# Conditioned transformer layers with attention, MLPs and experts over four sequences

A Trainium2 kernel in Tile, and a series of changes to it. Each change is traced through the code, then its result is given.

Python generators describe the stages of each batch, and `interleave` steps two streams of them, `STREAM_A` and `STREAM_M`, plus `conditioning`, against a model clock `clock[0]`. PE is under `tc.manual_schedule`, so matmuls and transposes run in the order in which `interleave` emits them; VectorE, ScalarE, GpSimd and the DMAs follow their data and slots. A stage yields either a cost or an `Until`, and among the stages that are due the one with the lowest `at` minus lead is stepped. Weights arrive through `Ring` loads into `wa` (two slots) and `wm` (four slots), `wm` being shared with the probabilities of stream M. Score tiles of both streams share two `two` slots in PSUM, stream A's probabilities have three `probs` slots, and `scored` keeps the two streams' `scores` calls apart.

## The inputs

The reference program's inputs, by name, type and shape:

~~~text
x: float32 [4, 512, 512]
cond_2048: float32 [4, 512]
pos_BxS: int32 [4, 512]
mask_1x1xSxS_ff0: float32 [1, 1, 512, 512]
L0_cond_W_ada: float32 [1024, 512]
L0_cond_b_ada: float32 [1024]
L0_cond_Wq: float32 [512, 512]
L0_cond_Wkd: float32 [128, 512]
L0_cond_Wku: float32 [128, 128]
L0_cond_Wvu: float32 [128, 128]
L0_cond_Wo: float32 [512, 512]
L1_cond_ln1_w: float32 [512]
L1_cond_ln1_tw: float32 [512, 512]
L1_cond_ln2_w: float32 [512]
L1_cond_ln2_tw: float32 [512, 512]
L1_cond_Wq: float32 [512, 512]
L1_cond_Wk: float32 [64, 512]
L1_cond_Wv: float32 [64, 512]
L1_cond_Wo: float32 [512, 512]
L1_cond_Wg: float32 [2048, 512]
L1_cond_Wu: float32 [2048, 512]
L1_cond_Wd: float32 [512, 2048]
L2_cond_Wqkv: float32 [1536, 512]
L2_cond_q_bias: float32 [512]
L2_cond_v_bias: float32 [512]
L2_cond_scale_mul_log: float32 [1, 16, 1, 1]
L2_cond_Wproj: float32 [512, 512]
L2_cond_bproj: float32 [512]
L2_cond_Wada: float32 [3072, 512]
L2_cond_bada: float32 [3072]
L2_cond_Wfc1: float32 [2048, 512]
L2_cond_bfc1: float32 [2048]
L2_cond_Wfc2: float32 [512, 2048]
L2_cond_bfc2: float32 [512]
L3_cond_W1: float32 [8, 64, 256]
L3_cond_b1: float32 [8, 256]
L3_cond_W2: float32 [8, 256, 64]
L3_cond_b2: float32 [8, 64]
L3_cond_emb_W: float32 [512, 1024]
L3_cond_emb_b: float32 [1024]
L3_cond_ln_g: float32 [512]
L3_cond_ln_b: float32 [512]
L3_cond_out_W: float32 [512, 512]
L3_cond_out_b: float32 [512]
~~~

## The kernel

This version passes the check below. Parts that the changes do not touch are left out, as marked.

~~~python
import math
from contextlib import ExitStack
import numpy as np
import concourse.bass as bass
import concourse.tile as tile
from concourse import mybir
from concourse.masks import make_identity
from concourse._compat import with_exitstack
F32 = mybir.dt.float32
I32 = mybir.dt.int32
AF = mybir.ActivationFunctionType
ALU = mybir.AluOpType
AX = mybir.AxisListType
PSUM = bass.MemoryType.PSUM
P = 128
B, S, C = 4, 512, 512
NT = S // P
NC = C // P
NEG = -1.0e30
LOWEST = -3.0e38
WIN = 192
MAGIC = 12582912.0
TWO_PI = 2.0 * math.pi
# ... lines 24 to 27 left out
UNITS = (
# ... lines 29 to 34 left out
)
def split(value: float, first_ulp: float, bits: int, n: int) -> list[float]:
    parts, ulp = [], first_ulp
    for _ in range(n):
        part = math.floor(value / ulp) * ulp
        parts.append(part)
        value -= part
        ulp /= 2.0**bits
    return [*parts, value]
class Ring:
    def __init__(self, load, pool, dram, tag, n, names):
        self.fetch, self.pool, self.dram, self.tag, self.n = load, pool, dram, tag, n
        self.names, self.tiles, self.taken = names, [], 0
    def load(self, upto):
        while len(self.tiles) < min(upto, len(self.names)):
            name = self.names[len(self.tiles)]
            t = self.pool.tile([P, NC, C], F32, tag=self.tag, name=f"{self.tag}_{len(self.tiles)}_{name}", bufs=self.n)
            self.fetch(t, self.dram[UNITS.index(name)].rearrange("(c p) n -> p c n", p=P))
            self.tiles.append(t)
    def take(self, *names):
        self.load(self.taken + max(self.n, len(names)))
        got = []
        for name in names:
            assert self.names[self.taken] == name, (name, self.names[self.taken])
            got.append(self.tiles[self.taken])
            self.taken += 1
        return got[0] if len(got) == 1 else got
A2_UNITS = ["q2", "k2", "v2", "proj2"]
A01_UNITS = ["q0", "o0", "q1", "o1"]
M1_UNITS = ["gate0", "up0", "gate1", "up1", "down0", "gate2", "up2", "down1", "gate3", "up3", "down2", "down3"]
M2_UNITS = ["fc1_0", "fc1_1", "fc2_0", "fc1_2", "fc2_1", "fc1_3", "fc2_2", "fc2_3", "exp", "out3"]
COND_UNITS = [
    ["ada0_s", "ada0_t"], ["tw1", "tw2"], ["ada2_s1", "ada2_s2"], ["ada2_t1", "ada2_t2"],
    ["ada2_g1", "ada2_g2"], ["emb_s", "emb_t"],
]
UNITS_OF = {"a01": A01_UNITS, "a2": A2_UNITS, "m1": M1_UNITS, "m2": M2_UNITS}
STREAM_A = [(0, "a01", 0), (2, "a2", 0), (3, "a2", 1), (4, "a01", 2), (5, "a01", 3), (6, "a2", 2), (7, "a2", 3), (8, "m2", 3)]
STREAM_M = [(0, "a01", 1), (1, "m1", 0), (2, "m1", 1), (3, "m2", 0), (4, "m2", 1), (5, "m1", 2), (6, "m1", 3), (7, "m2", 2)]
BEFORE = {"m1": "a01", "a2": "m1", "m2": "a2"}
WORK = {"a01": 157.8, "a2": 126.7, "m1": 166.5, "m2": 147.5}
NORM, COPY = 7.0, 1.1
SOFT0, SOFT1, SOFT2 = (4.2, 4.2), (4.8, 6.5), (5.0, 6.8)
PRODUCT = 0.858
AHEAD, AHEAD2 = 0.06, 0.16
@with_exitstack
def cond_seq_kernel(ctx: ExitStack, tc: tile.TileContext, a: dict, out: bass.AP):
    nc = tc.nc
    const = ctx.enter_context(tc.tile_pool(name="const", bufs=1))
    work = ctx.enter_context(tc.tile_pool(name="work", bufs=1))
    small = ctx.enter_context(tc.tile_pool(name="small", bufs=4))
    dram = ctx.enter_context(tc.tile_pool(name="dram", bufs=1, space=bass.MemoryType.DRAM))
    psS = ctx.enter_context(tc.tile_pool(name="psS", bufs=2, space=PSUM))
    psA = ctx.enter_context(tc.tile_pool(name="psA", bufs=2, space=PSUM))
    psM = ctx.enter_context(tc.tile_pool(name="psM", bufs=2, space=PSUM))
    uid = iter(range(1 << 30))
    clock = [0.0]
    def name(s):
        return f"{s}_{next(uid)}"
    def two_banks():
        return psS.tile([P, 2, 512], F32, tag="two", name=name("two"))
    def buf(tag, bufs=1, shape=(P, NC, C)):
        return work.tile(list(shape), F32, tag=tag, name=name(tag), bufs=bufs)
    def part_of(flat, at, shape):
        if len(flat.shape) == 3:
            flat = flat.rearrange("p c n -> p (c n)")
        v = flat[:, at : at + math.prod(shape)]
        if len(shape) == 2:
            v = v.rearrange("p (i n) -> p i n", n=shape[1])
        elif len(shape) == 3:
            v = v.rearrange("p (i j n) -> p i j n", j=shape[1], n=shape[2])
        return v
    def tiny(shape, tag):
        return small.tile(shape, F32, tag=tag, name=name(tag))
    latest = [None]
    def mm(*args, **kw):
        latest[0] = nc.tensor.matmul(*args, **kw)
    def tr(*args):
        latest[0] = nc.tensor.transpose(*args)
    def load(dst, src):
        dma = nc.sync.dma_start(out=dst, in_=src)
        if latest[0] is not None:
            tc.add_manual_dep(
                dma.ins, latest[0].ins.name,
                mybir.DependencyInfo(mybir.DependencyClass.Sync, mybir.DependencyReason.DATA), reason="load",
            )
    turn = [0]
    def evict(dst, src):
        turn[0] ^= 1
        if turn[0]:
            nc.scalar.copy(dst, src)
        else:
            nc.vector.tensor_copy(dst, src)
    class Until:
        def __init__(self, *times):
            self.times = times
        @property
        def time(self):
            return max(t() if callable(t) else t for t in self.times)
    class Side:
        def __init__(self, pools, tags, ring):
            self.pools, self.ring = pools, ring
            (self.n_tag, self.h_tag, self.row_tag), self.count, self.tight = tags, 0, False
            self.free = [0.0] * (2 * len(pools))
        def bank(self):
            pool = self.pools[self.count % len(self.pools)]
            self.count += 1
            return pool.tile([P, 512], F32, tag="bank", name=name("bank"))
        def at(self):
            return self.free[0]
        def used(self, cost):
            self.free = self.free[1:] + [clock[0] + cost + COPY]
            return cost
        def n(self):
            return buf(self.n_tag)
        def h(self):
            return buf(self.h_tag)
        def row(self, src):
            t = buf(self.row_tag, 2, (P, C))
            load(t, src.to_broadcast([P, C]))
            return t
    class AttentionSide(Side):
        def t1(self):
            return buf("t1", 2, (P, 512))
        def t2(self):
            return buf("t2", 1, (P, 512))
        def keys(self, k, v):
            return part_of(buf("kT"), 0, k), part_of(buf("v"), 0, v)
        def probs(self, width):
            if width <= 256:
                t = buf("probs", 3, (P, 2 * 512))
                return [part_of(t, 2 * width * i, (2, width)) for i in range(2)]
            return [part_of(buf("probs", 3, (P, 2 * 512)), 0, (2, width)) for _ in range(2)]
        def pT(self, n):
            return [buf("pT", 4, (P, 2 * 512)) for _ in range(n)]
        def some(self):
            return part_of(self.pT(1)[0], 0, (512,))
        def hid(self):
            return [part_of(t, 0, (2, 512)) for t in self.pT(2)]
        def pair(self):
            t = two_banks()
            return [t[:, 0, :], t[:, 1, :]]
    class OtherSide(Side):
        def t1(self):
            return buf("mt", 3, (P, 512))
        t2 = t1
        def keys(self, k, v):
            t = buf("x", 3)
            return part_of(t, 0, k), part_of(t, 1024, v)
        def probs(self, width):
            t = buf("wm", 4)
            return [part_of(t, 1024 * i, (2, width)) for i in range(2)]
        def pT(self, n):
            t = buf("hid", 2)
            return [part_of(t, 1024 * i, (1024,)) for i in range(n)]
        def some(self):
            return part_of(buf("hid", 2), 0, (512,))
        def hid(self):
            return [buf("hid", 2)]
        def pair(self):
            return [self.bank(), self.bank()]
    def units_of(stream, kinds):
        return sum((UNITS_OF[kind] for _, kind, _ in stream if kind in kinds), [])
    ringA = Ring(load, work, a["units"], "wa", 2, units_of(STREAM_A, ("a01", "a2", "m2")))
    ringM = Ring(load, work, a["units"], "wm", 4, units_of(STREAM_M, ("m1", "m2")))
    ringC = Ring(load, work, a["units"], "wm", 4, sum(COND_UNITS, []))
    sideA = AttentionSide([psA], ("nq", "h", "arow"), ringA)
    sideM = OtherSide([psM], ("mn", "mT", "mrow"), ringM)
    last = AttentionSide([psA], ("nq", "h", "arow"), ringA)
    xs = [None] * B
    def load_x(b):
        xs[b] = buf("x", 3)
        load(xs[b], a["x"][b].rearrange("(t p) c -> p t c", p=P))
    load_x(0)
    ringC.load(2)
    load_x(1)
    ringA.load(1)
    vec = const.tile([P, V_END], F32, name="vec")
    nc.gpsimd.dma_start(out=vec, in_=a["vecs"])
    cT = const.tile([P, NC, B], F32, name="cT")
    nc.gpsimd.dma_start(out=cT, in_=a["cond"].rearrange("p (c b) -> p c b", b=B))
    pos_i = const.tile([P, B * NT], I32, name="pos_i")
    nc.gpsimd.dma_start(out=pos_i, in_=a["pos"])
    freq = const.tile([P, 48], F32, name="freq")
    nc.gpsimd.dma_start(out=freq, in_=a["freq"].to_broadcast([P, 48]))
    wkv = const.tile([P, 2, P], F32, name="wkv")
    nc.gpsimd.dma_start(out=wkv, in_=a["wkuv"].rearrange("p (s n) -> p s n", n=P))
    def chunks(i):
        t = const.tile([P, NC], F32, name=name("chunks"))
        nc.gpsimd.dma_start(out=t, in_=a["rows"][i, :].rearrange("(c p) -> p c", p=P))
        return t
    vb, b2 = chunks(R_VB), chunks(R_B2)
    mul = const.tile([P, 16], F32, name="mul")
    nc.gpsimd.dma_start(out=mul, in_=a["mul"].to_broadcast([P, 16]))
    bias2 = const.tile([P, NT, 512], F32, name="bias2")
    nc.gpsimd.dma_start(out=bias2, in_=a["bias"].rearrange("(t p) k -> p t k", p=P))
    ident = const.tile([P, P], F32, name="ident")
    make_identity(nc, ident)
    neg_half = const.tile([P, 16], F32, name="neg_half")
    nc.gpsimd.memset(neg_half, -0.5)
    half_pi = const.tile([P, 1], F32, name="half_pi")
    nc.gpsimd.memset(half_pi, math.pi / 2)
    sT = const.tile([P, NC, B], F32, name="sT")
    nc.scalar.activation(sT, cT, AF.Silu)
    def trig(ang, k, e, sin, nsin, cos):
        r = ang
        def nearest(period):
            nc.vector.tensor_scalar(k, r, 1.0 / period, MAGIC, ALU.mult, ALU.add)
            nc.vector.tensor_scalar(k, k, -MAGIC, None, ALU.add)
        def less(part):
            nc.vector.scalar_tensor_tensor(r, k, -part, r, ALU.mult, ALU.add)
        far = TWO_PI * 2.0**17
# ... lines 246 to 262 left out
    def tables(label, n, half, tokens, freqs):
        scratch = buf("hid", 2)
        ang, k, e = (scratch[:, i, 0 : n * half] for i in range(3))
        nc.vector.tensor_tensor(
            ang.rearrange("p (t i) -> p t i", i=half),
            tokens.unsqueeze(2).to_broadcast([P, n, half]),
            freqs.unsqueeze(1).to_broadcast([P, n, half]),
            ALU.mult,
        )
        parts = [const.tile([P, n * half], F32, name=f"{label}_{i}") for i in range(3)]
        trig(ang, k, e, *parts)
        return [t.rearrange("p (t i) -> p t i", i=half) for t in parts]
    def rope(dst, src, table, i, heads, half, u1, u2):
        sin, nsin, cos = (x[:, i, :] for x in table)
        rot = [P, heads, half]
# ... lines 278 to 287 left out
        for d in dst:
            nc.gpsimd.tensor_tensor(d, u1, u2, ALU.add)
    def norm(n, src, eps, rms=False):
        mv = tiny([P, NT, 2], "mv")
        for t in range(NT):
            st = tiny([P, 6], "st")
            nc.vector.bn_stats(st, src[:, t, :])
            nc.vector.bn_aggr(mv[:, t, :], st)
        var = tiny([P, NT], "var")
        if rms:
            nc.vector.tensor_tensor(var, mv[:, :, 0], mv[:, :, 0], ALU.mult)
            nc.vector.scalar_tensor_tensor(var, var, eps, mv[:, :, 1], ALU.add, ALU.add)
        else:
            nc.vector.tensor_scalar(var, mv[:, :, 1], eps, None, ALU.add)
        rstd = tiny([P, NT], "rstd")
        nc.gpsimd.tensor_tensor(rstd, var, neg_half[:, 0:NT], ALU.pow)
        for t in range(NT):
            if rms:
                nc.vector.tensor_scalar(n[:, t, :], src[:, t, :], rstd[:, t : t + 1], None, ALU.mult)
            else:
                nc.vector.tensor_scalar(
                    n[:, t, :], src[:, t, :], mv[:, t, 0:1], rstd[:, t : t + 1], ALU.subtract, ALU.mult
                )
    def turned(side, n, hT, b, scale, shift=None):
        for c in range(NC):
            yield Until(side.at())
            p = side.bank()
            for t in range(NT):
                tr(p[:, t * P : (t + 1) * P], n[:, t, c * P : (c + 1) * P], ident)
            sc = scale[:, c, b : b + 1]
            if shift is None:
                if c % 2 == 0:
                    nc.scalar.activation(hT[:, c, :], p, AF.Identity, scale=sc)
                else:
                    nc.vector.tensor_scalar(hT[:, c, :], p, sc, None, ALU.mult)
            else:
                sh = shift[:, c, b : b + 1]
                if c % 2 == 0:
                    nc.scalar.activation(hT[:, c, :], p, AF.Identity, bias=sh, scale=sc)
                else:
                    nc.vector.tensor_scalar(hT[:, c, :], p, sc, sh, ALU.mult, ALU.add)
            yield side.used(0.45)
        yield Until(clock[0] + COPY)
    def heads_T(side, dst, t, src, ready):
        yield Until(side.at(), ready)
        p = side.bank()
        for c in range(NC):
            tr(p[:, c * P : (c + 1) * P], src[:, c * P : (c + 1) * P], ident)
        evict(dst[:, :, t * P : (t + 1) * P], p.rearrange("p (c q) -> p c q", q=P))
        yield side.used(0.45)
    def product(side, left, right, n=NC):
        yield Until(side.at())
        p = side.bank()
        for i in range(n):
            mm(p, lhsT=left(i), rhs=right(i), start=i == 0, stop=i == n - 1)
            if i < n - 1:
                yield PRODUCT
        return p
    def by_token(side, t, hT, unit):
        return product(side, lambda i: hT[:, i, t * P : (t + 1) * P], lambda i: unit[:, i, :])
    def soften(p, s, mx, width, scale):
        total, inv = tiny([P, 2], "total"), tiny([P, 2], "inv")
        for j in range(2):
            nc.scalar.activation(
                p[:, j, 0:width], s[:, j, 0:width], AF.Exp,
                bias=mx[:, j : j + 1], scale=scale, accum_out=total[:, j : j + 1],
            )
        nc.vector.reciprocal(inv, total)
        for j in range(2):
            nc.gpsimd.tensor_scalar(
                p[:, j, 0:width], p[:, j, 0:width], inv[:, j : j + 1], 1.0, ALU.mult, ALU.mult
            )
    def maxima(p, s, bias, width, scale):
        mx = tiny([P, 2], "mx")
        for j in range(2):
            nc.vector.tensor_tensor_reduce(
                out=p[:, j, 0:width], in0=s[:, j, 0:width], in1=bias, scale=scale, scalar=LOWEST,
                op0=ALU.add, op1=ALU.max, accum_out=mx[:, j : j + 1],
            )
        neg = tiny([P, 2], "neg")
        nc.vector.tensor_scalar(neg, mx, -1.0, None, ALU.mult)
        return neg
    scored = [0.0, 0.0]
    def attention(side, units, scores, back, values, soft, work):
        def ahead(u):
            p = scores(u)
            end = clock[0] + work[0]
            scored[0] = end + soft[1] - 2.2
            return p, [end + s for s in soft]
        yield Until(lambda: max(scored))
        p, late = ahead(units[0]), []
        yield work[0]
        for i, u in enumerate(units):
            cost, more = 0.0, i + 1 < len(units)
            when = [0.0]
            if len(late) == 2:
                when += [side.at(), late[0][2]]
            if more:
                when.append(lambda: max(scored))
            yield Until(*when)
            if len(late) == 2:
                values(*late.pop(0)[:2])
                cost += side.used(work[1])
            nxt = ahead(units[i + 1]) if more else None
            if side.tight:
                scored[1] = math.inf if more else 0.0
            yield cost + (work[0] if more else 0.0)
            pT = yield from back(u, *p)
            if side.tight:
                scored[1] = 0.0
            late.append((u, pT, clock[0] + 0.45 + COPY + 0.5))
            p = nxt
        for u, pT, ready in late:
            yield Until(side.at(), ready)
            values(u, pT)
            yield side.used(work[1])
        yield Until(clock[0] + COPY)
    def turn_full(side):
        def back(u, p, ready):
            pTs = [part_of(t, 0, (2, NT, P)) for t in side.pT(2)]
            for i in range(2):
                for j in range(2):
                    yield Until(side.at(), ready[i])
                    k = side.bank()
                    for at in range(NT):
                        tr(k[:, at * P : (at + 1) * P], p[i][:, j, at * P : (at + 1) * P], ident)
                    evict(pTs[i][:, j, :, :], k.rearrange("p (i q) -> p i q", q=P))
                    yield side.used(0.45)
            return pTs
        return back
    def project_out(side, ctxT, unit, finish):
        for t in range(NT):
            finish(t, (yield from by_token(side, t, ctxT, unit)))
            yield side.used(PRODUCT)
    def onto(b):
        def finish(t, ps):
            nc.vector.tensor_tensor(xs[b][:, t, :], xs[b][:, t, :], ps, ALU.add)
        return finish
    shared = {}
    def unit_for(b, which):
        if b == 1:
            return shared[which]
        if which in ("wkd", "wkv1"):
            t = buf("wk", 1, (P, NC, P))
            load(t, a[which].rearrange("(c p) n -> p c n", p=P))
        else:
            t = ringA.take(which)
        shared[which] = t
        return t
    mask = const.tile([P, WIN + NT + 1], F32, name="mask")
# ... lines 438 to 447 left out
    tok_i = const.tile([P, NT], I32, name="tok_i")
    nc.gpsimd.iota(tok_i, pattern=[[P, NT]], base=0, channel_multiplier=1)
    tok = const.tile([P, NT], F32, name="tok")
# ... lines 451 to 453 left out
    def keys_of(t):
        return (t * P - 64, WIN, 2 * t - 1) if t else (0, P, 0)
    def quarter(g):
        return slice(32 * g, 32 * g + 32)
    def attention0(b, side):
# ... lines 459 to 539 left out
        def blocks(qt):
            first, near, seen = keys_of(qt)
            return [(0, P), (P, near + seen - P)] if seen else [(0, P)]
        def back(u, p, ready):
            pT = part_of(side.pT(1)[0], 0, (2, 512))
            for i, (at, n) in enumerate(blocks(u[1])):
                yield Until(side.at(), ready[1])
                ps = side.bank()
                for g in range(4):
                    tr(ps[0:n, g * P : (g + 1) * P], p[g // 2][:, g % 2, at : at + n], ident)
                evict(pT[0:n, i, :], ps[0:n, :])
                yield side.used(0.45)
            return pT
        def values(u, pT):
            c, qt = u
            o, bl = side.bank(), blocks(qt)
            for i, (at, n) in enumerate(bl):
                for g in range(4):
                    mm(
                        o[quarter(g), 0:P], lhsT=v[0:n, qt, i, quarter(g)],
                        rhs=pT[0:n, i, g * P : (g + 1) * P], start=i == 0, stop=i == len(bl) - 1,
                    )
            evict(ctxT[:, c, qt * P : (qt + 1) * P], o[:, 0:P])
# ... lines 563 to 565 left out
    def attention1(b, side):
        n, wkv1 = side.n(), unit_for(b, "wkv1")
        norm(n, xs[b], 1e-6, rms=True)
        yield Until(clock[0] + NORM)
        hT = side.h()
        yield from turned(side, n, hT, b, coefs["n1"])
        yield Until(side.at())
        kv = side.bank()
        for t in range(NT):
            for i in range(NC):
                mm(
                    kv[:, t * P : (t + 1) * P], lhsT=hT[:, i, t * P : (t + 1) * P], rhs=wkv1[:, i, :],
                    start=i == 0, stop=i == NC - 1,
                )
        yield side.used(3.43)
        kT, v = side.keys((512,), (NT, 64))
        kvv = kv.rearrange("p (t n) -> p t n", n=P)
        nc.scalar.copy(v, kvv[:, :, 64:128])
        k2 = side.some()
        k2v = k2.rearrange("p (t d n) -> p t d n", d=2, n=64)
        u1, u2 = side.t1(), side.t2()
        for t in range(NT):
            part = slice(t * 64, (t + 1) * 64)
            rope(
                [k2v[:, t, 0, :], k2v[:, t, 1, :]], kvv[:, t, 0:64], tabs["1"], b * NT + t, 1, 32,
                u1[:, part], u2[:, part],
            )
        qT = side.n()
# ... lines 594 to 596 left out
            rope([q], (yield from by_token(side, t, hT, unit)), tabs["1"], b * NT + t, 8, 32, q, side.t2())
            yield side.used(PRODUCT)
            if late:
                yield from heads_T(side, qT, *late)
            late = (t, q, clock[0] + 4.0)
        yield Until(side.at())
        ps = side.bank()
        for t in range(NT):
            part = slice(t * P, (t + 1) * P)
            tr(ps[:, part], k2[:, part], ident)
        evict(kT, ps)
        yield side.used(0.45)
        yield from heads_T(side, qT, *late)
        yield Until(clock[0] + COPY)
        ctxT = side.h()
        def half(j):
            return slice(64 * j, 64 * j + 64)
        def scores(u):
            c2, qt = u
            p = side.probs(512)
            for i in range(2):
                s = two_banks()
                for j in range(2):
                    mm(
                        s[:, j, :], lhsT=qT[half(j), 2 * c2 + i, qt * P : (qt + 1) * P], rhs=kT[half(j), :],
                        start=True, stop=True,
                    )
                raw, neg = tiny([P, 2], "mx"), tiny([P, 2], "neg")
                nc.vector.tensor_reduce(raw, s, axis=AX.X, op=ALU.max)
                nc.vector.tensor_scalar(neg, raw, -0.125, None, ALU.mult)
                soften(p[i], s, neg, 512, 0.125)
            return p
        def values(u, pT):
            c2, qt = u
            o = side.bank().rearrange("p (i q) -> p i q", q=P)
            for i in range(2):
                for at in range(NT):
                    for j in range(2):
                        mm(
                            o[half(j), i, :], lhsT=v[:, at, :], rhs=pT[i][:, j, at, :],
                            start=at == 0, stop=at == NT - 1,
                        )
            evict(ctxT[:, 2 * c2 : 2 * c2 + 2, qt * P : (qt + 1) * P], o[:, 0:2, :])
        units = [(c2, qt) for c2 in range(2) for qt in range(NT)]
        side.tight = side is sideA
        yield from attention(side, units, scores, turn_full(side), values, SOFT1, (2.2, 1.9))
        side.tight = False
        yield from project_out(side, ctxT, unit_for(b, "o1"), onto(b))
    def groups(up, down):
        hid = yield from up(0)
        for g in range(4):
            ahead = (yield from up(g + 1)) if g < 3 else None
            yield from down(g, hid)
            hid = ahead
    def mlp1(b, side):
        n = side.n()
        norm(n, xs[b], 1e-6, rms=True)
        yield 0
        hT = side.h()
        yield from turned(side, n, hT, b, coefs["n2"])
        def up(g):
            gate, upper = side.ring.take(f"gate{g}", f"up{g}")
            (hid,) = side.hid()
            for f in range(4):
                part = slice(f * P, (f + 1) * P)
                pg = yield from product(side, lambda i: gate[:, i, part], lambda i: hT[:, i, :])
                t = side.t1()
                nc.scalar.activation(t, pg, AF.Tanh, scale=0.5)
# ... lines 665 to 670 left out
        def down(g, hid):
            unit = side.ring.take(f"down{g}")
            for t in range(NT):
                ps = yield from by_token(side, t, hid, unit)
                nc.vector.tensor_tensor(xs[b][:, t, :], xs[b][:, t, :], ps, ALU.add)
                yield side.used(PRODUCT)
# ... lines 677 to 679 left out
    gates = dram.tile([2, B, C], F32, name="gates")
    def attention2(b, side):
# ... lines 682 to 689 left out
        for which, dst in (("q2", qT), ("k2", kT)):
            unit = side.ring.take(which)
            for t in range(NT):
                ps = yield from by_token(side, t, hT, unit)
                q, sq = side.t1(), side.t2()
                if which == "q2":
                    nc.vector.tensor_tensor(q, ps, qb, ALU.add)
                else:
                    nc.vector.tensor_copy(q, ps)
                nc.scalar.activation(sq, q, AF.Square)
                ss, inv = tiny([P, 16], "ss"), tiny([P, 16], "inv16")
                nc.vector.tensor_reduce(ss, sq.rearrange("p (h d) -> p h d", d=32), axis=AX.X, op=ALU.add)
                nc.vector.tensor_scalar(ss, ss, 1e-24, None, ALU.max)
                nc.gpsimd.tensor_tensor(inv, ss, neg_half, ALU.pow)
                if which == "q2":
# ... lines 705 to 713 left out
            evict(v[:, t, :], (yield from by_token(side, t, hT, unit)))
            yield side.used(PRODUCT)
            if t == 1:
                yield from heads_T(side, *late)
        ctxT = side.h()
        def scores(u):
            c, qt = u
            s = [two_banks() for _ in range(2)]
            for g in range(4):
                mm(
                    s[g // 2][:, g % 2, :], lhsT=qT[quarter(g), c, qt * P : (qt + 1) * P],
                    rhs=kT[quarter(g), c, :], start=True, stop=True,
                )
            p = side.probs(512)
            for q, sc in zip(p, s):
                soften(q, q, maxima(q, sc, bias2[:, qt, :], 512, 1.0), 512, 1.0)
            return p
        def values(u, pT):
            c, qt = u
            o = side.bank()
            for at in range(NT):
                for g in range(4):
                    mm(
                        o[quarter(g), 0:P], lhsT=v[:, at, c * P + 32 * g : c * P + 32 * g + 32],
                        rhs=pT[g // 2][:, g % 2, at, :], start=at == 0, stop=at == NT - 1,
                    )
            nc.vector.tensor_scalar(ctxT[:, c, qt * P : (qt + 1) * P], o[:, 0:P], vb[:, c : c + 1], None, ALU.add)
        units = [(c, qt) for c in range(NC) for qt in range(NT)]
        yield from attention(side, units, scores, turn_full(side), values, SOFT2, (1.2, 1.1))
        pb, gate = side.row(a["rows"][R_PROJ : R_PROJ + 1, :]), side.row(gates[0, b : b + 1, :])
        def finish(t, ps):
            u = side.t1()
            nc.vector.tensor_tensor(u, ps, pb, ALU.add)
            nc.gpsimd.tensor_tensor(u, u, gate, ALU.mult)
            nc.gpsimd.tensor_tensor(xs[b][:, t, :], xs[b][:, t, :], u, ALU.add)
        yield from project_out(side, ctxT, side.ring.take("proj2"), finish)
    def mlp2(b, side):
        n = side.n()
        norm(n, xs[b], 1e-6)
        fb, gate = side.row(a["rows"][R_FC2 : R_FC2 + 1, :]), side.row(gates[1, b : b + 1, :])
        yield 0
        hT = side.h()
        yield from turned(side, n, hT, b, coefs["s2"], coefs["h2"])
        def up(g):
            unit, hid = side.ring.take(f"fc1_{g}"), side.hid()
            per = 4 // len(hid)
            for f in range(4):
                ps = yield from product(side, lambda i: unit[:, i, f * P : (f + 1) * P], lambda i: hT[:, i, :])
                at = V_FC1 + 4 * g + f
                h = hid[f // per]
                nc.vector.tensor_scalar(h[:, f % per, :], ps, vec[:, at : at + 1], None, ALU.add)
                if f % per == per - 1:
                    nc.scalar.activation(h, h, AF.Gelu_apprx_tanh)
                yield side.used(PRODUCT)
            return hid, clock[0] + 5.0
# ... lines 769 to 784 left out
    def experts(b, side):
# ... lines 786 to 796 left out
        def first(p):
            hid = side.hid()
            per = 4 // len(hid)
            def at(j, f):
                return hid[2 * j // per][:, (2 * j + f) % per, :]
# ... lines 802 to 819 left out
            return at, clock[0] + 4.5
        def second(p, at, ready):
            yield Until(side.at(), ready)
            ps = side.bank()
# ... lines 824 to 832 left out
            return yT, clock[0] + COPY
        def third(p, yT, ready):
            yield Until(side.at(), ready)
            ps = side.bank()
            for t in range(NT):
                tr(ps[:, t * P : (t + 1) * P], yT[:, t * P : (t + 1) * P], ident)
            evict(y[:, :, p * P : (p + 1) * P], ps.rearrange("p (t n) -> p t n", n=P))
            yield side.used(0.45)
# ... lines 841 to 861 left out
    def col(i):
        return vec[:, i : i + NC].unsqueeze(2).to_broadcast([P, NC, B])
    def coef(label):
        coefs[label] = const.tile([P, NC, B], F32, name=f"coef_{label}")
        return coefs[label]
    def conditioning(side):
        def products(names, cond, biases=()):
            units = ringC.take(*names)
            yield Until(side.at())
            ps, rows = side.bank(), buf("arow", 2, (P, 512))
            nc.gpsimd.memset(rows, 0.0)
            for i in range(NC):
                for j, u in enumerate(units):
                    mm(
                        ps[32 * j : 32 * j + B, :], lhsT=cond[:, i, :], rhs=u[:, i, :], start=i == 0, stop=i == NC - 1
                    )
            for j in range(len(units)):
                at = slice(32 * j, 32 * j + B)
                if j < len(biases):
                    nc.vector.tensor_tensor(rows[at, :], ps[at, :], biases[j], ALU.add)
                    nc.sync.dma_start(out=gates[j], in_=rows[at, :])
                else:
                    evict(rows[at, :], ps[at, :])
            yield side.used(3.5)
            if biases:
                return None
            yield Until(side.at(), clock[0] + 2.0)
            ps = side.bank()
            for c in range(NC):
                tr(ps[:, c * P : (c + 1) * P], rows[:, c * P : (c + 1) * P], ident)
            side.used(0.45)
            v = ps.rearrange("p (c n) -> p c n", n=P)
            return [v[:, :, 32 * j : 32 * j + B] for j in range(len(units))]
        def one_plus(label, v, bias):
            nc.vector.scalar_tensor_tensor(coef(label), v, 1.0, col(bias), ALU.add, ALU.add)
        def plus(label, v, bias):
            nc.vector.tensor_tensor(coef(label), v, col(bias), ALU.add)
        s, t = yield from products(COND_UNITS[0], cT)
        one_plus("s0", s, V_ADA_S)
        plus("t0", t, V_ADA_T)
        yield 0.45
        yield Until(30.0)
        posf = const.tile([P, B * NT], F32, name="posf")
        nc.vector.tensor_copy(posf, pos_i)
        tabs["1"] = tables("tab1", B * NT, 32, posf, freq[:, 0:32])
        got = yield from products(COND_UNITS[1], cT)
        for label, v, gain in zip(("n1", "n2"), got, (V_LN1, V_LN2)):
            nc.vector.scalar_tensor_tensor(coef(label), v, 1.0, col(gain), ALU.add, ALU.mult)
        yield 0.45
        yield Until(24.0)
        s1, s2 = yield from products(COND_UNITS[2], sT)
        one_plus("s1", s1, V_S1)
        one_plus("s2", s2, V_S2)
        yield 0.45
        yield Until(36.0)
# ... lines 917 to 922 left out
        for j, r in enumerate((R_G1, R_G2)):
            at = slice(32 * j, 32 * j + B)
            nc.sync.dma_start(out=t[at, :], in_=a["rows"][r : r + 1, :].to_broadcast([B, C]))
            biases.append(t[at, :])
        yield from products(COND_UNITS[4], sT, biases)
        yield Until(60.0)
# ... lines 929 to 935 left out
        yield 0.45
        ringM.load(2)
    def a01(b, side):
        yield from attention0(b, side)
        yield from attention1(b, side)
    def m2(b, side):
        yield from mlp2(b, side)
        yield from experts(b, side)
    stages = {"a01": a01, "a2": attention2, "m1": mlp1, "m2": m2}
    ended = {}
    class Stage:
        def __init__(self, place, kind, b, side):
            self.place, self.kind, self.b = place, kind, b
            self.steps, self.done, self.wait = stages[kind](b, side), 0.0, Until(0.0)
            self.step()
            self.wait = Until(ended.get((BEFORE.get(kind), b), -NORM) + NORM)
        def step(self):
            got = next(self.steps, None)
            if isinstance(got, Until):
                self.wait = got
            elif got is not None:
                self.wait, self.done = Until(0.0), self.done + got
                clock[0] += got
            return got is not None
        @property
        def until(self):
            return self.wait.time
        @property
        def at(self):
            return self.place + self.done / WORK[self.kind]
    class Stream:
        def __init__(self, places, side):
            self.places, self.side, self.now, self.ahead = list(places), side, None, None
        def begin(self):
            if self.ahead is None and self.places and (self.now is None or self.now.kind == "m1"):
                place, kind, b = self.places[0]
                if kind in BEFORE and (BEFORE[kind], b) not in ended:
                    return
                if (kind, b) == ("m1", 1):
                    load_x(2)
                self.places.pop(0)
                self.ahead = Stage(place, kind, b, last if (kind, b) == ("m2", 3) else self.side)
            if self.now is None:
                self.now, self.ahead = self.ahead, None
        def step(self):
            if not self.now.step():
                ended[self.now.kind, self.now.b] = clock[0]
                if (self.now.kind, self.now.b) == ("m2", 0):
                    load_x(3)
                self.now = None
    def interleave():
        cond = conditioning(sideM)
        cond_until = Until(0.0)
        for _ in range(4):
            next(cond)
        streams = [Stream(STREAM_A, sideA), Stream(STREAM_M, sideM)]
        while True:
            for s in streams:
                s.begin()
            if cond and cond_until.time <= clock[0]:
                got = next(cond, None)
                if got is None:
                    cond = None
                elif isinstance(got, Until):
                    cond_until = got
                else:
                    clock[0] += got
                continue
            if not streams[1].now and len(last.pools) == 1:
                last.pools, last.free = [psA, psM], last.free + [0.0, 0.0]
            live = [s for s in streams if s.now]
            if not live:
                break
            ready = [s for s in live if s.now.until <= clock[0]]
            if ready:
                lead = {streams[0]: AHEAD2 if streams[1].now and streams[1].now.kind == "m2" else AHEAD}
                min(ready, key=lambda s: s.now.at - lead.get(s, 0.0)).step()
            else:
                clock[0] = min([s.now.until for s in live] + ([cond_until.time] if cond else []))
    with tc.manual_schedule(engines={mybir.EngineType.PE}):
        interleave()
def kernel(**inputs):
    import concourse.bacc as bacc
    from concourse.bass_utils import run_bass_kernel_spmd
    n = {k: np.asarray(v) for k, v in inputs.items()}
    def t(name):
        return n[name].T
    def cols(v):
        return v.reshape(-1, P).T
# ... lines 1025 to 1031 left out
    for i, x in enumerate(("g1", "g2", "s1", "s2", "t1", "t2")):
        units[f"ada2_{x}"] = ada2[:, i * C : (i + 1) * C]
    for i, x in enumerate(("q2", "k2", "v2")):
        units[x] = t("L2_cond_Wqkv")[:, i * C : (i + 1) * C]
    units["proj2"] = t("L2_cond_Wproj")
    for g in range(4):
        part = slice(g * C, (g + 1) * C)
        units[f"gate{g}"], units[f"up{g}"] = t("L1_cond_Wg")[:, part], t("L1_cond_Wu")[:, part]
        units[f"down{g}"] = t("L1_cond_Wd")[part]
        units[f"fc1_{g}"], units[f"fc2_{g}"] = t("L2_cond_Wfc1")[:, part], t("L2_cond_Wfc2")[part]
    units["emb_s"], units["emb_t"] = emb[:, :C], emb[:, C:]
# ... lines 1043 to 1052 left out
    def inverse(dim):
        powers = (10000.0 ** (np.arange(0, dim, 2) / dim)).astype(np.float32)
        return np.float32(1.0) / powers
# ... lines 1056 to 1071 left out
    aps = {
        k: nc.dram_tensor(f"in_{k}", v.shape, mybir.dt.from_np(v.dtype), kind="ExternalInput").ap()
        for k, v in arrays.items()
    }
    out = nc.dram_tensor("out_0", (B, S, C), F32, kind="ExternalOutput").ap()
# ... lines 1077 to 1081 left out
~~~

## The check

Each version is built for the chip and then run in the instruction-level simulator with its race detector on. The run must end, and the outputs must be finite and agree with the reference within bounds. A version can fail by a data race (a PSUM bank conflict among them), a semaphore race, a deadlock, NaN or inf, wrong values, a read of memory that it has not written, or a refusal by the build. The simulator fills memory that was never written with NaN and refuses most reads of bytes that still belong to an earlier tile. Tile gives a tile its slot at its first write; tiles of one tag take their slots in the order in which the code first writes them, while other ready work may be reordered; a deadlock over slots is found when the kernel is built.

## Change 1, to the kernel above

~~~diff
--- before.py
+++ after.py
@@ -900,7 +900,6 @@
         one_plus("s0", s, V_ADA_S)
         plus("t0", t, V_ADA_T)
         yield 0.45
-        yield Until(30.0)
         posf = const.tile([P, B * NT], F32, name="posf")
         nc.vector.tensor_copy(posf, pos_i)
         tabs["1"] = tables("tab1", B * NT, 32, posf, freq[:, 0:32])
~~~

The change removes `yield Until(30.0)` from `conditioning`, so `posf`, `tables` and the next `products` call are emitted without waiting for the model clock to reach 30. Two things are to be checked: whether every `wm` tile shared by `ringC` and `sideM.probs` gets its slot from matmuls earlier in PE order, and whether the `hid` scratch of `tables` is released before later `hid` tiles need it.

`ringC` and `sideM.probs` share four `wm` slots. The four `next(cond)` calls emit the matmuls of `COND_UNITS[0]` before any stage exists, with units 0 to 3 loaded. `ringC.take` for `tw1` and `tw2` then loads two more units, into the slots those matmuls free. The moved product reads only `tw1` and `tw2`, already loaded, and `cond` is stepped ahead of the streams once `Until(side.at())` is due. After each product at most two ring tiles stay unread. `attention` keeps two units alive, since `scores` of unit i + 1 precedes `back` of unit i, and a unit on `sideM` is one `wm` tile. That is 2 + 2 = 4 slots, so no tile waits on a later matmul.

`tables` takes one of two `hid` slots for `ang`, `k` and `e` and returns only `parts`, three `const` tiles, so no stage reads the scratch afterwards. Its inputs are `posf`, a VectorE copy of `pos_i`, and `freq`; both come from DMAs without PE. The scratch is therefore released whatever PE is waiting for, and `tabs["1"]` and `coefs["n1"]` exist before `attention1` reads them.

Verdict: it passes the check.

Result: the version passed the check.

## Change 2, to the kernel above

~~~diff
--- before.py
+++ after.py
@@ -954,7 +954,7 @@
             if isinstance(got, Until):
                 self.wait = got
             elif got is not None:
-                self.wait, self.done = Until(0.0), self.done + got
+                self.done += got
                 clock[0] += got
             return got is not None
         @property
~~~

The change stops `Stage.step` from resetting `self.wait` after a cost is yielded, so the last `Until` stays in force until another replaces it. Two things are to be checked: whether a retained `Until(lambda: max(scored))` comes due for the stage that itself set `scored[1]` to `math.inf`, and whether the resulting PE order releases each `two`, `probs` and `pT` slot before its next tile is needed.

After `yield cost + (work[0] if more else 0.0)` the stage still waits on its previous `Until(*when)`, which holds `lambda: max(scored)`. In `attention1` on `sideA`, `scored[1]` is inf by then, and only the same stage writes 0.0 back, after `back`. Stream M stops at its own `max(scored)`. Once `cond` is finished, `clock[0]` becomes inf, everything is due, and `at` minus lead alone chooses.

A's lead is 0.06 × 157.8 = 9.5. Counted from the first wait of `attention`, A through `scores(units[3])` has spent 4 × 2.2 + 8 × 0.45 + 1.9 = 14.3, and M at most 2.2. M's `scores` is emitted next, before A's `back` for `units[2]`.

`units[2]` holds two `probs` slots and `units[3]` the third, so A's second `Exp` has no destination and keeps one `two` slot. M's first score tile keeps the other: its `Exp` first-writes a `total` tile, which must follow A's unwritten one. M's second tile finds no `two` slot, and PE stops in front of the transposes that would free `probs`. The kernel deadlocks.

Verdict: it deadlocks.

Result: the version deadlocked.

~~~text
DeadlockException: Deadlock detected!
Tile probs_723_2931 (needed by I-2955, InstActivation from kernel.py::351) is waiting for a slot of tag 'probs' of pool 'work' (bufs=3); all of that tag's slots are held by probs_692_2827, probs_693_2828, probs_722_2930.
Tile two_740_2975 (needed by I-2976, InstMatmult from kernel.py::110) is waiting for a slot of tag 'two' of pool 'psS' (bufs=2); all of that tag's slots are held by two_729_2946, two_735_2961.
If the tiles on a line above must be live at the same time, raise bufs= for their tag or give some of them another tag.
  line 1077, in kernel: with tile.TileContext(nc) as tc:
~~~

## Change 3, on top of change 1

~~~diff
--- before.py
+++ after.py
@@ -75,7 +75,7 @@
 NORM, COPY = 7.0, 1.1
 SOFT0, SOFT1, SOFT2 = (4.2, 4.2), (4.8, 6.5), (5.0, 6.8)
 PRODUCT = 0.858
-AHEAD, AHEAD2 = 0.06, 0.16
+AHEAD = 0.06
 @with_exitstack
 def cond_seq_kernel(ctx: ExitStack, tc: tile.TileContext, a: dict, out: bass.AP):
     nc = tc.nc
@@ -374,7 +374,7 @@
             end = clock[0] + work[0]
             scored[0] = end + soft[1] - 2.2
             return p, [end + s for s in soft]
-        yield Until(lambda: max(scored))
+        yield Until(lambda: scored[0])
         p, late = ahead(units[0]), []
         yield work[0]
         for i, u in enumerate(units):
@@ -383,7 +383,7 @@
             if len(late) == 2:
                 when += [side.at(), late[0][2]]
             if more:
-                when.append(lambda: max(scored))
+                when.append(lambda: scored[0])
             yield Until(*when)
             if len(late) == 2:
                 values(*late.pop(0)[:2])
@@ -903,6 +903,7 @@
         posf = const.tile([P, B * NT], F32, name="posf")
         nc.vector.tensor_copy(posf, pos_i)
         tabs["1"] = tables("tab1", B * NT, 32, posf, freq[:, 0:32])
+        yield Until(12.0)
         got = yield from products(COND_UNITS[1], cT)
         for label, v, gain in zip(("n1", "n2"), got, (V_LN1, V_LN2)):
             nc.vector.scalar_tensor_tensor(coef(label), v, 1.0, col(gain), ALU.add, ALU.mult)
@@ -953,7 +954,7 @@
             if isinstance(got, Until):
                 self.wait = got
             elif got is not None:
-                self.wait, self.done = Until(0.0), self.done + got
+                self.done += got
                 clock[0] += got
             return got is not None
         @property
@@ -963,15 +964,15 @@
         def at(self):
             return self.place + self.done / WORK[self.kind]
     class Stream:
-        def __init__(self, places, side):
-            self.places, self.side, self.now, self.ahead = list(places), side, None, None
+        def __init__(self, places, side, lead):
+            self.places, self.side, self.lead, self.now, self.ahead = list(places), side, lead, None, None
         def begin(self):
             if self.ahead is None and self.places and (self.now is None or self.now.kind == "m1"):
                 place, kind, b = self.places[0]
                 if kind in BEFORE and (BEFORE[kind], b) not in ended:
                     return
-                if (kind, b) == ("m1", 1):
-                    load_x(2)
+                if kind == "a01" and b > 1:
+                    load_x(b)
                 self.places.pop(0)
                 self.ahead = Stage(place, kind, b, last if (kind, b) == ("m2", 3) else self.side)
             if self.now is None:
@@ -979,15 +980,13 @@
         def step(self):
             if not self.now.step():
                 ended[self.now.kind, self.now.b] = clock[0]
-                if (self.now.kind, self.now.b) == ("m2", 0):
-                    load_x(3)
                 self.now = None
     def interleave():
         cond = conditioning(sideM)
         cond_until = Until(0.0)
         for _ in range(4):
             next(cond)
-        streams = [Stream(STREAM_A, sideA), Stream(STREAM_M, sideM)]
+        streams = [Stream(STREAM_A, sideA, AHEAD), Stream(STREAM_M, sideM, 0.0)]
         while True:
             for s in streams:
                 s.begin()
@@ -1007,8 +1006,7 @@
                 break
             ready = [s for s in live if s.now.until <= clock[0]]
             if ready:
-                lead = {streams[0]: AHEAD2 if streams[1].now and streams[1].now.kind == "m2" else AHEAD}
-                min(ready, key=lambda s: s.now.at - lead.get(s, 0.0)).step()
+                min(ready, key=lambda s: s.now.at - s.lead).step()
             else:
                 clock[0] = min([s.now.until for s in live] + ([cond_until.time] if cond else []))
     with tc.manual_schedule(engines={mybir.EngineType.PE}):
~~~

The change retains a stage's last `Until`, makes attention wait on `scored[0]` alone, fixes each stream's lead, adds `Until(12.0)`, and calls `load_x` for later batches when `a01` begins. Two things are to be checked: whether the work releasing the `x` slot for `xs[3]` precedes in PE order the transposes that need it, and whether retained waits and `scored[0]` keep `two` tiles free of circular waits.

`a2` of batch 1 begins only after `("m1", 1)` has ended, when stream M has `m2` of batch 0 next, with keys 3 to 4. Stream A must then emit all of `a01` for batch 2, with keys 3.94 to 4.94, before `load_x(3)`. The work that frees `xs[0]` therefore comes first in PE order, and this place holds.

In `attention1`, `scores` at clock T sets `scored[0]` to T + 2.2 + 6.5 − 2.2 = T + 6.5. The retained `Until` keeps A out of `back` until that moment, when M's wait on the same number also falls due; `scored[1]` is no longer read. After `scores(units[3])` A has spent 14.3 since its first wait in `attention`, which less a lead of 0.06 × 157.8 = 9.5 is 4.8. M has at most 2.2 and emits `scores` first.

Three `probs` slots hold `units[2]` twice and `units[3]` once, so A's second `Exp` waits and keeps a `two` slot. M's first tile keeps the other, its `total` being ordered behind A's. M's second tile has no slot, and PE never reaches A's `back`.

Verdict: it deadlocks.

Result: the version deadlocked.

~~~text
DeadlockException: Deadlock detected!
Tile probs_723_2931 (needed by I-2955, InstActivation from kernel.py::351) is waiting for a slot of tag 'probs' of pool 'work' (bufs=3); all of that tag's slots are held by probs_691_2826, probs_692_2827, probs_722_2930.
Tile two_740_2975 (needed by I-2976, InstMatmult from kernel.py::110) is waiting for a slot of tag 'two' of pool 'psS' (bufs=2); all of that tag's slots are held by two_729_2946, two_735_2961.
If the tiles on a line above must be live at the same time, raise bufs= for their tag or give some of them another tag.
  line 1074, in kernel: with tile.TileContext(nc) as tc:
~~~

## Change 4, on top of change 1

~~~diff
--- before.py
+++ after.py
@@ -75,7 +75,7 @@
 NORM, COPY = 7.0, 1.1
 SOFT0, SOFT1, SOFT2 = (4.2, 4.2), (4.8, 6.5), (5.0, 6.8)
 PRODUCT = 0.858
-AHEAD, AHEAD2 = 0.06, 0.16
+AHEAD = 0.06
 @with_exitstack
 def cond_seq_kernel(ctx: ExitStack, tc: tile.TileContext, a: dict, out: bass.AP):
     nc = tc.nc
@@ -903,6 +903,7 @@
         posf = const.tile([P, B * NT], F32, name="posf")
         nc.vector.tensor_copy(posf, pos_i)
         tabs["1"] = tables("tab1", B * NT, 32, posf, freq[:, 0:32])
+        yield Until(12.0)
         got = yield from products(COND_UNITS[1], cT)
         for label, v, gain in zip(("n1", "n2"), got, (V_LN1, V_LN2)):
             nc.vector.scalar_tensor_tensor(coef(label), v, 1.0, col(gain), ALU.add, ALU.mult)
@@ -963,15 +964,15 @@
         def at(self):
             return self.place + self.done / WORK[self.kind]
     class Stream:
-        def __init__(self, places, side):
-            self.places, self.side, self.now, self.ahead = list(places), side, None, None
+        def __init__(self, places, side, lead):
+            self.places, self.side, self.lead, self.now, self.ahead = list(places), side, lead, None, None
         def begin(self):
             if self.ahead is None and self.places and (self.now is None or self.now.kind == "m1"):
                 place, kind, b = self.places[0]
                 if kind in BEFORE and (BEFORE[kind], b) not in ended:
                     return
-                if (kind, b) == ("m1", 1):
-                    load_x(2)
+                if kind == "a01" and b > 1:
+                    load_x(b)
                 self.places.pop(0)
                 self.ahead = Stage(place, kind, b, last if (kind, b) == ("m2", 3) else self.side)
             if self.now is None:
@@ -979,15 +980,13 @@
         def step(self):
             if not self.now.step():
                 ended[self.now.kind, self.now.b] = clock[0]
-                if (self.now.kind, self.now.b) == ("m2", 0):
-                    load_x(3)
                 self.now = None
     def interleave():
         cond = conditioning(sideM)
         cond_until = Until(0.0)
         for _ in range(4):
             next(cond)
-        streams = [Stream(STREAM_A, sideA), Stream(STREAM_M, sideM)]
+        streams = [Stream(STREAM_A, sideA, AHEAD), Stream(STREAM_M, sideM, 0.0)]
         while True:
             for s in streams:
                 s.begin()
@@ -1007,8 +1006,7 @@
                 break
             ready = [s for s in live if s.now.until <= clock[0]]
             if ready:
-                lead = {streams[0]: AHEAD2 if streams[1].now and streams[1].now.kind == "m2" else AHEAD}
-                min(ready, key=lambda s: s.now.at - lead.get(s, 0.0)).step()
+                min(ready, key=lambda s: s.now.at - s.lead).step()
             else:
                 clock[0] = min([s.now.until for s in live] + ([cond_until.time] if cond else []))
     with tc.manual_schedule(engines={mybir.EngineType.PE}):
~~~

The change gives each stream a fixed lead, adds `Until(12.0)` before the second conditioning product, and calls `load_x` for batches 2 and 3 when their `a01` stage begins. Two things are to be checked: whether `ringC` loads and `sideM.probs` tiles take `wm` slots without a circular wait, and whether all work releasing the `x` slot for `xs[3]` precedes in PE order the work needing it.

At clock 12 `ringC` has `tw1` and `tw2` loaded and unread; the first pair was read by matmuls emitted before the streams existed. `take` loads two more units, but the product's matmuls need only the resident pair, and `cond` is stepped ahead of both streams when due. After each product at most two ring tiles are unread, and `attention` on `sideM` keeps two `probs` tiles alive, unit i and unit i + 1. Four `wm` slots cover them. For the `two` slots, in A's `attention1` `scored[1] = math.inf` still keeps M's `scores` out until A's `back` is finished.

`x` has three slots. `a01` of batch 2 follows `a2` of batch 1, which needs `("m1", 1)` ended and hence `a01` of batch 1 finished, so the `keys` tile of `sideM` is free for `xs[2]`. From that start of `a2`, M has `m2` of batch 0 next, keys 3 to 4. A emits `a2`, then 157.8 of `a01` at keys 3.94 to 4.94, before `load_x(3)`. The lower key is stepped whenever due, so the work freeing `xs[0]` precedes the transposes that need `xs[3]`.

Verdict: it passes the check.

Result: the version passed the check.

## Change 5, on top of change 4

~~~diff
--- before.py
+++ after.py
@@ -203,7 +203,7 @@
     xs = [None] * B
     def load_x(b):
         xs[b] = buf("x", 3)
-        load(xs[b], a["x"][b].rearrange("(t p) c -> p t c", p=P))
+        nc.sync.dma_start(out=xs[b], in_=a["x"][b].rearrange("(t p) c -> p t c", p=P))
     load_x(0)
     ringC.load(2)
     load_x(1)
@@ -313,7 +313,7 @@
             yield Until(side.at())
             p = side.bank()
             for t in range(NT):
-                tr(p[:, t * P : (t + 1) * P], n[:, t, c * P : (c + 1) * P], ident)
+                nc.tensor.transpose(p[:, t * P : (t + 1) * P], n[:, t, c * P : (c + 1) * P], ident)
             sc = scale[:, c, b : b + 1]
             if shift is None:
                 if c % 2 == 0:
@@ -332,14 +332,14 @@
         yield Until(side.at(), ready)
         p = side.bank()
         for c in range(NC):
-            tr(p[:, c * P : (c + 1) * P], src[:, c * P : (c + 1) * P], ident)
+            nc.tensor.transpose(p[:, c * P : (c + 1) * P], src[:, c * P : (c + 1) * P], ident)
         evict(dst[:, :, t * P : (t + 1) * P], p.rearrange("p (c q) -> p c q", q=P))
         yield side.used(0.45)
     def product(side, left, right, n=NC):
         yield Until(side.at())
         p = side.bank()
         for i in range(n):
-            mm(p, lhsT=left(i), rhs=right(i), start=i == 0, stop=i == n - 1)
+            nc.tensor.matmul(p, lhsT=left(i), rhs=right(i), start=i == 0, stop=i == n - 1)
             if i < n - 1:
                 yield PRODUCT
         return p
@@ -374,7 +374,7 @@
             end = clock[0] + work[0]
             scored[0] = end + soft[1] - 2.2
             return p, [end + s for s in soft]
-        yield Until(lambda: max(scored))
+        yield Until(lambda: scored[0])
         p, late = ahead(units[0]), []
         yield work[0]
         for i, u in enumerate(units):
@@ -383,7 +383,7 @@
             if len(late) == 2:
                 when += [side.at(), late[0][2]]
             if more:
-                when.append(lambda: max(scored))
+                when.append(lambda: scored[0])
             yield Until(*when)
             if len(late) == 2:
                 values(*late.pop(0)[:2])
~~~

The change issues the `load_x` DMA without a manual dependency, leaves `latest` unchanged in `turned`, `heads_T` and `product`, and makes attention wait on `scored[0]` alone. Two things are to be checked: whether every `x`, `wa` and `wm` load still follows its slot's last reader without blocking a load that reader needs, and whether both streams' `scores` calls obtain `two` tiles without a circular wait.

`load` adds one edge, from the last PE instruction recorded in `latest`. The diff drops that edge for `x` and moves others to an older instruction, adding none. A slot's release depends on every accessor of its tile, whether called through `mm` or `nc.tensor`, so each load still waits for its last reader. `latest` never feeds `clock[0]`, so PE order does not change through it, and a smaller set of edges closes no new circle.

Both streams call `scores` together only in `a01` of batches 0 and 1. In `attention1`, A's `scores` at T keeps M's out until T + 6.5. The unit before it was scored no later than T − 6.5, so its `ready` times are at most T + 0.5 and T + 2.2. `self.wait` is reset, and A may enter `back` after its cost, by T + 4.1. M can put in two banks of 0.45 before its third waits for `COPY`; A's two banks for `p[0]` still start by T + 5.45. Those transposes free one `probs` slot, the only one missing, so A's `Exp` runs and `two` is released.

Verdict: it passes the check.

Result: the version passed the check.

## Change 6, on top of change 4

~~~diff
--- before.py
+++ after.py
@@ -573,7 +573,7 @@
         kv = side.bank()
         for t in range(NT):
             for i in range(NC):
-                mm(
+                nc.tensor.matmul(
                     kv[:, t * P : (t + 1) * P], lhsT=hT[:, i, t * P : (t + 1) * P], rhs=wkv1[:, i, :],
                     start=i == 0, stop=i == NC - 1,
                 )
@@ -603,7 +603,7 @@
         ps = side.bank()
         for t in range(NT):
             part = slice(t * P, (t + 1) * P)
-            tr(ps[:, part], k2[:, part], ident)
+            nc.tensor.transpose(ps[:, part], k2[:, part], ident)
         evict(kT, ps)
         yield side.used(0.45)
         yield from heads_T(side, qT, *late)
@@ -617,7 +617,7 @@
             for i in range(2):
                 s = two_banks()
                 for j in range(2):
-                    mm(
+                    nc.tensor.matmul(
                         s[:, j, :], lhsT=qT[half(j), 2 * c2 + i, qt * P : (qt + 1) * P], rhs=kT[half(j), :],
                         start=True, stop=True,
                     )
@@ -632,7 +632,7 @@
             for i in range(2):
                 for at in range(NT):
                     for j in range(2):
-                        mm(
+                        nc.tensor.matmul(
                             o[half(j), i, :], lhsT=v[:, at, :], rhs=pT[i][:, j, at, :],
                             start=at == 0, stop=at == NT - 1,
                         )
@@ -720,7 +720,7 @@
             c, qt = u
             s = [two_banks() for _ in range(2)]
             for g in range(4):
-                mm(
+                nc.tensor.matmul(
                     s[g // 2][:, g % 2, :], lhsT=qT[quarter(g), c, qt * P : (qt + 1) * P],
                     rhs=kT[quarter(g), c, :], start=True, stop=True,
                 )
@@ -733,7 +733,7 @@
             o = side.bank()
             for at in range(NT):
                 for g in range(4):
-                    mm(
+                    nc.tensor.matmul(
                         o[quarter(g), 0:P], lhsT=v[:, at, c * P + 32 * g : c * P + 32 * g + 32],
                         rhs=pT[g // 2][:, g % 2, at, :], start=at == 0, stop=at == NT - 1,
                     )
~~~

The change calls `nc.tensor` directly in parts of `attention1` and `attention2`, so those matmuls and transposes no longer update `latest`, which `load` uses for its manual dependency. Two things are to be checked: whether each `wa`, `wm` and row load still waits for its slot's last reader, and whether loads tied to an older PE instruction keep an order in which none blocks another that PE needs first.

`mm` and `tr` issue the same `nc.tensor` call and then store it in `latest[0]`. Calling `nc.tensor` directly leaves every instruction and its place in PE order as it was, because neither `clock[0]` nor any `Until` reads `latest`. A slot's release is built from all accesses to the tile, so the `kv` matmuls still hold `wkv1`, and readers of `wa`, `wm` and `arow` still hold theirs. After `attention` in `attention2`, `side.row` gets its edge from the newest instruction still recorded, at the oldest the last transpose of `turn_full`, and not from the last `values` matmul; the `arow` slot still waits for its readers.

`latest` still advances in `product`, `turned`, `heads_T` and `turn_full`. A load now has an edge from an older PE instruction, which precedes the load's consumer, and an edge from its slot's readers, emitted before that consumer too. `Ring.take` asserts that units are used in load order. Here a load waiting for one tag leaves loads of other tags free to go, since among these loads only tiles of one tag keep code order. Every edge of a load points back in PE order, and the diff moves none to a later instruction, so no new circle can form.

Verdict: it passes the check.

Result: the version passed the check.

## Change 7, to the kernel above

~~~diff
--- before.py
+++ after.py
@@ -974,7 +974,7 @@
                 if (kind, b) == ("m1", 1):
                     load_x(2)
                 self.places.pop(0)
-                self.ahead = Stage(place, kind, b, last if (kind, b) == ("m2", 3) else self.side)
+                self.ahead = Stage(place, kind, b, last if place >= 8 and self.side is sideA else self.side)
             if self.now is None:
                 self.now, self.ahead = self.ahead, None
         def step(self):
@@ -1001,14 +1001,13 @@
                 else:
                     clock[0] += got
                 continue
-            if not streams[1].now and len(last.pools) == 1:
-                last.pools, last.free = [psA, psM], last.free + [0.0, 0.0]
             live = [s for s in streams if s.now]
             if not live:
                 break
             ready = [s for s in live if s.now.until <= clock[0]]
             if ready:
-                lead = {streams[0]: AHEAD2 if streams[1].now and streams[1].now.kind == "m2" else AHEAD}
+                other = streams[1].now and streams[1].now.kind
+                lead = {streams[0]: -2.0 if other == "half0" else AHEAD2 if other == "m2" else AHEAD}
                 min(ready, key=lambda s: s.now.at - lead.get(s, 0.0)).step()
             else:
                 clock[0] = min([s.now.until for s in live] + ([cond_until.time] if cond else []))
~~~

The change selects `last` by place and side, keeps `last.pools` at `psA` after the other stream ends, and adds a lead of -2.0 for a kind named `half0`. Two things are to be checked: whether the new condition and lead expression give every stage in `STREAM_A` and `STREAM_M` a valid side and order, and whether `m2` for batch 3 can run with only the two `bank` slots of `psA`.

`STREAM_A` has one entry with place 8, `(8, "m2", 3)`, and `STREAM_M` ends at place 7. So `place >= 8 and self.side is sideA` picks `last` for exactly that stage. `stages` has the keys `a01`, `a2`, `m1` and `m2`; no kind equals `"half0"`, so the lead is `AHEAD2` when `other` is `"m2"` and `AHEAD` otherwise, also when stream M is over and `other` is `None`. Every stage has a side and a numeric key.

With one pool, `bank` always draws on `psA`, two slots, and `last.free` has 2 × 1 entries to match. Stream A contains no `m1`, so its stages follow one another and no other stage takes `psA` banks meanwhile. In `mlp2`, `up` runs one `product` at a time, and its VectorE reader is emitted before the next `side.bank()`; `third` takes one bank and evicts it. In these lines a bank waits only for readers of matmuls or transposes earlier in PE order. The readers in `up` write `hid` tiles: two per group, two groups alive in `groups`, four `pT` slots. `m2` of batches 0 to 2 already runs on `sideM`, whose one pool `psM` has two slots too. Two banks are enough.

Verdict: it passes the check.

Result: the version passed the check.
